# A change to a kernel

A Trainium2 kernel in raw Bass. Each change is traced through the code before it is run; then its result is given, and at the end why.

## The inputs

The reference program's inputs, by name, type and shape:

~~~text
L0_attn_hidden_states: float32 [2, 512, 512]
L0_attn_Wq: float32 [4096, 512]
L0_attn_Wk: float32 [1024, 512]
L0_attn_Wv: float32 [1024, 512]
L0_attn_Wo: float32 [512, 4096]
L0_attn_Wg: float32 [4096, 512]
L0_attn_Win: float32 [32, 512]
L0_attn_dt_bias: float32 [32]
L0_attn_A_log_bias: float32 [32]
L0_attn_gnorm_w: float32 [128]
L0_ffn_weight: float32 [512, 512]
L0_ffn_wscale: float32 [512, 1]
L0_ffn_wbias: float32 [512, 1]
L0_c: float32 [2, 512]
L0_wmod: float32 [512, 3072]
L1_attn_wq: float32 [512, 512]
L1_attn_bq: float32 [512]
L1_attn_wk: float32 [512, 128]
L1_attn_bk: float32 [128]
L1_attn_wv: float32 [512, 128]
L1_attn_bv: float32 [128]
L1_ffn_W_res: float32 [16, 512]
L1_ffn_W_pre: float32 [4, 512]
L1_ffn_W_post: float32 [4, 512]
L1_ffn_H_res_base: float32 [4, 4]
L1_ffn_H_pre_base: float32 [4]
L1_ffn_H_post_base: float32 [4]
L1_ffn_gate: float32 [1]
L1_ffn_W_branch: float32 [128, 128]
L1_c: float32 [2, 512]
L1_wmod: float32 [512, 3072]
~~~

## The kernel

This version passes the check below. Parts that the changes do not touch are left out, as marked.

~~~python
import numpy as np
import concourse.bass as bass
from concourse import mybir
from contextlib import ExitStack
F32 = mybir.dt.float32
F32R = mybir.dt.float32r
BF16 = mybir.dt.bfloat16
ALU = mybir.AluOpType
ACTF = mybir.ActivationFunctionType
AX = mybir.AxisListType
B, L, HID = 2, 512, 512
H, KVH, D, CH = 32, 8, 128, 128
NT = B * L // 128
NG = KVH * B
NSLOT = NG * 4
# ... lines 16 to 20 left out
    def up(self, *event):
        if Sig.numbering:
            assert event not in self.at, event
            self.n += self.step
            self.at[event] = self.n
        return self.sem, self.step
# ... lines 27 to 34 left out
def bc(ap, axis, n):
    a = ap.unsqueeze(axis)
    shape = list(a.shape)
    shape[axis] = n
    return a.to_broadcast(shape)
# ... lines 40 to 45 left out
def build(nc, I, out, cst_w):
# ... lines 47 to 72 left out
    ve = sb("ve", [128, NT])
# ... lines 74 to 78 left out
    acc = sb("acc", [128, NT, 512])
# ... lines 80 to 149 left out
    mt = {}
    hh = [over(0, "hh0", [128, 4, 512]), over(8, "hh1", [128, 4, 512])]
# ... lines 152 to 158 left out
        mt[0, 2, b] = over(72 + 2 * b, f"mt02{b}", [128, 512])
        mt[0, 5, b] = over(76 + 2 * b, f"mt05{b}", [128, 512])
# ... lines 161 to 193 left out
        for n, blk in enumerate((2, 4, 3, 5)):
# ... lines 195 to 205 left out
    fs = {n_: sb(n_, s_) for n_, s_ in (
# ... lines 207 to 217 left out
    d_q = nc.dram_tensor("q_scr", (2, 2, 2, 2, 2, 64, 512), F32, kind="Internal").ap()
    d_k = nc.dram_tensor("k_scr", (2, 2, 128, 512), F32, kind="Internal").ap()
    d_g = nc.dram_tensor("g_scr", (2, 128, 128), F32, kind="Internal").ap()
# ... lines 221 to 235 left out
    d_mt = {(blk, b): dma_sig(f"d_mt{blk}{b}") for blk in range(6) for b in range(2)}
# ... lines 237 to 242 left out
    v_fw, v_fT, v_res, v_ln, v_hl, v_ffn, v_aw, v_qkv, v_part, v_pt, v_nm, v_mx, v_out = [sig(n) for n in
        ("v_fw", "v_fT", "v_res", "v_ln", "v_hl", "v_ffn", "v_aw", "v_qkv", "v_part", "v_pt", "v_nm", "v_mx", "v_out")]
    v_gt, v_lg, v_sk, v_hp, v_mix, v_rot = [sig(n) for n in ("v_gt", "v_lg", "v_sk", "v_hp", "v_mix", "v_rot")]
# ... lines 246 to 249 left out
    a_gt, a_ss, a_hc, a_sk, a_hp, a_xs, a_br, a_mix = [sig(n) for n in
        ("a_gt", "a_ss", "a_hc", "a_sk", "a_hp", "a_xs", "a_br", "a_mix")]
    g_head, g_rope, g_dec, g_xc, g_stm, g_rs = [sig(n) for n in ("g_head", "g_rope", "g_dec", "g_xc", "g_stm", "g_rs")]
    g_x, g_ln, g_vp, g_rot, g_mix, g_rr, g_pre = [sig(n) for n in ("g_x", "g_ln", "g_vp", "g_rot", "g_mix", "g_rr", "g_pre")]
# ... lines 254 to 287 left out
        return (b, grp - 1) if grp else (b - 1, 7)
    def wide(ap):
        return ap.rearrange("p (n q h r) -> p h n r q", q=8, h=2, r=8)
    def inner(ap):
        return ap.rearrange("p (n r q) -> p n r q", r=8, q=8)
    def key_cols(ap):
# ... lines 294 to 299 stand in the diff
        return n % 2, n
    def unit_before(n):
        n -= 2
        return (n // 3, (2, 0, 1)[n % 3]) if n >= 0 else None
    def col(of, b, c, k):
        return colv[:, "fa".index(of), b, c, k:k + 1]
    def by_rows(x):
        return x.rearrange("p t i j -> p (t i) j")
    def by_cols(x):
        return x.rearrange("p t i j -> p t j i")
    class Stages:
# ... lines 311 to 322 left out
        def spin(self):
            self.nspin += 1
            return (4, 5, 6)[(self.nspin - 1) % 3]
# ... lines 326 to 328 left out
        def swap(self, key):
            self.ropes.append(key)
            n = len(self.ropes) - 1
            return n % 2, self.ropes[n - 2] if n > 1 else None
        def nothing(self, *a):
            pass
# ... lines 335 to 341 stand in the diff
        project = rope = sigmoid = copy_v = split_tile = send_tile = mod_product = mod_row = nothing
        def send(self, queue="sp"):
            k = self.sent
            self.sent += 1
            if k < len(plan):
                self.send_tile(k, queue)
# ... lines 348 to 368 left out
        def mod_block(self):
            bk, m = self.bank(), self.nmod
            self.nmod += 1
            layer, blk = plan[self.nsplit][1]
# ... lines 373 to 376 left out
            self.mod_row(m, layer, blk, bk, self.nsplit - 1)
            self.drain[bk] = v_mod(m, "copy")
    class Tensor(Stages):
# ... lines 380 to 388 left out
        def head_cols(self):
# ... lines 390 to 395 left out
            mm.then_inc(*p_head.up("cols"))
        def h_turn(self, b, k):
# ... lines 398 to 400 left out
            if bk == 0:
                pe.wait_ge(*v_head("cols"))
# ... lines 403 to 521 left out
        def loop_end(self):
            last = NSLOT - 1
            self.drain[bS], self.drain[bY], self.drain[bC] = v_Sd(last), v_norm("yn", last), v_st(last - 1)
            self.drain[bO] = v_acc(last)
        def w_turn(self, k, bk):
# ... lines 527 to 533 left out
        def turn_h(self, of, b, k, bk, z_, prev):
# ... lines 535 to 542 left out
        def by_token(self, i, hi, lo, width, bk, buf):
            pe, c, sl = self.e, 0, slice(i % 4 * 128, i % 4 * 128 + 128)
# ... lines 545 to 549 left out
        def ffn(self, i, bk):
# ... lines 551 to 597 left out
        def vproj(self, b, j):
# ... lines 599 to 605 left out
            o, sl = banks[6][:, j * 128:(j + 1) * 128], slice(j * 128, (j + 1) * 128)
# ... lines 607 to 642 left out
        def scores_b(self, b, qd, kt, pr, g, bk):
            pe, p = self.e, 2 * qd + pr
            if kt == 0 and pr == 0 and g == 0:
# ... lines 646 to 648 left out
            pe.matmul(banks[bk], k_[64 * g:64 * g + 50, p // 4, kt * 128:(kt + 1) * 128], q_[64 * g:64 * g + 50, p % 8, :], start=True,
                      stop=True).then_inc(*p_b.up(b, qd, kt, pr, g))
            self.drain[bk] = a_exp(b, qd, kt, pr, g)
        def pv(self, b, qd, kt):
            pe = self.e
            pe.wait_ge(*a_exp(b, qd, kt, 1, 1))
            if kt == 0:
                pe.wait_ge(*self.drain[7])
            for u in range(4):
                mm = pe.matmul(banks[7][32 * u:32 * u + 32, :], vps[b][:, kt, qd // 2 + 4 * (u // 2), :], Pb[kt % 2][:, u, :],
                               start=(kt == 0), stop=(kt == 3))
            mm.then_inc(*p_pv.up(b, qd, kt))
            self.drain[7] = a_oS(b, qd)
        def out2(self, b, qd, bk):
            pe = self.e
            pe.wait_ge(*a_oS(b, qd))
            pe.wait_ge(*self.drain[bk])
            for i in range(4):
                mm = pe.transpose(banks[bk][:, i * 128:(i + 1) * 128], oS[:, i * 128:(i + 1) * 128], ident)
            mm.then_inc(*p_oT.up(b, qd))
# ... lines 669 to 675 stand in the diff
            mm.then_inc(*p_lg.up("T", i))
            self.drain[bk] = a_hc(i)
        def logits(self, i, bk):
            pe, sl = self.e, slice(i % 2 * 128, i % 2 * 128 + 128)
            pe.wait_ge(*a_hc(i))
            if i == 0:
                pe.wait_ge(*d_r("rw"))
            pe.wait_ge(*self.drain[bk])
            for k in range(4):
                mm = pe.matmul(banks[bk][:, 0:24], hT4[:, k, sl], rwt[:, k, :], start=(k == 0), stop=(k == 3))
            mm.then_inc(*p_lg.up("l", i))
            self.drain[bk] = v_lg(i)
        def rest1(self, i):
# ... lines 689 to 691 left out
            pe.transpose(banks[z_][:, 0:128], xp[z_][:, :], ident).then_inc(*p_br.up("T", i))
        def rest2(self, i):
            pe, z_ = self.e, i % 2
            pe.wait_ge(*a_br("T", i))
            pe.matmul(banks[z_][:, 128:256], xpT[z_][:, :], wbr[:, :], start=True, stop=True).then_inc(*p_br.up("y", i))
            self.drain[z_] = a_br("y", i)
        def col_turn(self, bk):
# ... lines 699 to 703 left out
    class Vector(Stages):
        def silu(self):
            ve = self.e
            ve.wait_ge(*a_head("tanh"))
            ve.tensor_scalar(sc_raw[:, :], sc_raw[:, :], 0.5, None, ALU.mult).then_inc(*v_head.up("half"))
            ve.wait_ge(*v_head("half"))
# ... lines 710 to 713 left out
        def x_stats(self, b):
            ve = self.e
            for i in range(4 * b, 4 * b + 4):
                ve.wait_ge(*d_x[i]("x"))
                ve.bn_stats(bst[:, i, :], acc[:, i, :]).then_inc(*v_head.up("bs", i))
# ... lines 719 to 721 left out
                ve.tensor_scalar(ve_(i), mv[:, i, 1:2], 1e-5, None, ALU.add).then_inc(*v_head.up("ve", i))
# ... lines 723 to 726 left out
        def head_cols(self):
            ve = self.e
            ve.wait_ge(*p_head("cols"))
            ve.tensor_copy(colm[:, :, :, :].rearrange("p j k b -> p (j k b)"), banks[0][:, 0:16]).then_inc(*v_head.up("cols"))
        def h_rows(self, i):
# ... lines 732 to 734 left out
            ve.tensor_scalar(hb[i][:, :], acc[:, i, :], mv[:, i, 0:1], rs[:, i:i + 1], ALU.subtract, ALU.mult).then_inc(*v_head.up("hn", i))
        def h_mod(self, b, k):
            ve, bk, sl = self.e, hbank[b][k], slice(b * 512, (b + 1) * 512)
            if (b, k) in act_full:
                ve.wait_ge(*a_head("hF", b, k))
            else:
                ve.wait_ge(*a_head("hhi", b, k))
                ve.wait_ge(*p_head("hT", 0, 3))
                ve.wait_ge(*v_head("cols"))
# ... lines 744 to 746 left out
            ve.tensor_tensor(hTl[:, k, sl], hb[k][:, :], hTh[:, k, sl].bitcast(F32), ALU.subtract).then_inc(*v_head.up("hlo", b, k))
        def win_split(self):
# ... lines 749 to 752 left out
            ve.tensor_tensor(winl[:, :, :], winr[:, :, :], winh[:, :, :].bitcast(F32), ALU.subtract).then_inc(*v_head.up("winl"))
# ... lines 754 to 808 left out
        def gcols(self):
# ... lines 810 to 815 left out
            ve.tensor_tensor(bhn(ww), banks[7][:, 0:256], bhn(gcol), ALU.subtract).then_inc(*v_dt.up("tot"))
# ... lines 817 to 820 left out
        def split_tile(self, k, kind, h):
# ... lines 822 to 824 left out
            ve.tensor_tensor(lo, raw[k % NRAW][:, :], hi.bitcast(F32), ALU.subtract).then_inc(*v_wl.up(k))
# ... lines 826 to 838 left out
        def mod_row(self, m, layer, blk, bk, k):
# ... lines 840 to 847 left out
            if blk in (2, 5):
# ... lines 849 to 855 left out
                ve.scalar_tensor_tensor(out=d[:, :], in0=d[:, :], scalar=2.0, in1=modt[:, :], op0=ALU.mult, op1=ALU.subtract).then_inc(*v_mod.up(m, "row"))
# ... lines 857 to 863 left out
        def norm_a(self, s):
            ve = self.e
            ve.wait_ge(*a_sq(s))
            ve.tensor_reduce(ssm[:, :], sq[:, :, :], AX.X, ALU.add).then_inc(*v_norm.up("ssm", s))
# ... lines 868 to 871 left out
        def norm_b(self, s):
# ... lines 873 to 876 left out
            ve.tensor_tensor(yn[:, :, :], quad(banks[bY][:, :]), bc(rsm[:, :], 2, 128), ALU.mult).then_inc(*v_norm.up("yn", s))
# ... lines 878 to 888 left out
        def fold_a(self, s):
# ... lines 890 to 895 left out
            ve.tensor_tensor(yTl[:, :, :], yF[:, :, :], yTh[:, :, :].bitcast(F32), ALU.subtract).then_inc(*v_yl.up(s))
        def fold_b(self, s):
            ve, i = self.e, 4 * (s // 4 % 2) + s % 4
            ve.wait_ge(*p_o(s))
            if s < 8:
                ve.tensor_copy(acc[:, i, :], banks[bO][:, :]).then_inc(*v_acc.up(s))
            else:
                ve.tensor_tensor(acc[:, i, :], acc[:, i, :], banks[bO][:, :], ALU.add).then_inc(*v_acc.up(s))
        def w_values(self, part):
# ... lines 905 to 910 left out
            elif part < 3:
# ... lines 912 to 914 left out
                ve.scalar_tensor_tensor(out=b, in0=a, scalar=0.0, in1=b, op0=ALU.is_lt, op1=ALU.subtract).then_inc(*v_fw.up("sign", part))
# ... lines 916 to 920 left out
        def w_turn(self, k, bk):
            ve = self.e
            ve.wait_ge(*a_fT(k))
            ve.tensor_tensor(fTl[:, k, :], banks[bk][:, :], fTh[:, k, :].bitcast(F32), ALU.subtract).then_inc(*v_fT.up(k))
        def residual(self, of, i):
            ve, b = self.e, i // 4
            if of == "f":
                ve.wait_ge(*v_acc(56 + i))
                ve.wait_ge(*d_mt[2, b](0))
                ve.tensor_tensor(acc[:, i, :], acc[:, i, :], mt[0, 2, b][:, :], ALU.mult).then_inc(*v_res.up(of, i))
            else:
                h_ = hh[b][:, i % 4, :]
# ... lines 933 to 940 stand in the diff
            ve.bn_aggr(mv[:, i, :], bst[:, i, :]).then_inc(*v_ln.up(of, "ba", i))
            ve.wait_ge(*v_ln(of, "ba", i))
            ve.tensor_scalar(nmean[:, i:i + 1], mv[:, i, 0:1], -1.0, None, ALU.mult).then_inc(*v_ln.up(of, "nm", i))
            ve.tensor_scalar(ve_(i), mv[:, i, 1:2], 1e-5, None, ALU.add).then_inc(*v_ln.up(of, "ve", i))
        def scaled_rows(self, i):
            ve, b = self.e, i // 4
            h_ = hh[b][:, i % 4, :]
# ... lines 948 to 953 stand in the diff
            ve.tensor_tensor(hT2l[b][:, k, :], hF[z_][:, :], hT2h[b][:, k, :].bitcast(F32), ALU.subtract).then_inc(*v_hl.up(of, b, k))
        def ffn(self, i, bk):
            ve, b = self.e, i // 4
            ve.wait_ge(*p_ffn(i))
            ve.wait_ge(*d_mt[5, b](0))
            ve.tensor_tensor(xin[i][:, :], banks[bk][:, :], mt[0, 5, b][:, :], ALU.mult).then_inc(*v_ffn.up(i))
        def conv(self, part):
            ve = self.e
            if part < 8:
                half, k = part // 4, part % 4
                ve.wait_ge(*a_aw(part))
                inc = v_aw.up("q") if part == 7 else v_aw.up("q", part)
                ve.tensor_tensor(inner(aql[:, half, k, :]), wide(aqr[:, k, :])[:, half, :, :, :], inner(aqh[:, half, k, :]).bitcast(F32),
                                 ALU.subtract).then_inc(*inc)
            elif part == 8:
                ve.wait_ge(*a_aw("k", 2))
                ve.tensor_tensor(kwl[:, 0, :, :, :].rearrange("p k h x -> p (k h x)"), kp[:, :, :, :].rearrange("p k h x -> p (k h x)"),
                                 kwh[:, 0, :, :, :].rearrange("p k h x -> p (k h x)").bitcast(F32), ALU.subtract)
                for h in range(2):
                    v = ve.tensor_tensor(kwl[:, 1, :, h, :], kp[:, :, 1 - h, :], kwh[:, 1, :, h, :].bitcast(F32), ALU.subtract)
                v.then_inc(*v_aw.up("k"))
            else:
                ve.wait_ge(*a_aw("v"))
                ve.tensor_tensor(vwl[:, :, :], akr[:, :, 128:256], vwh[:, :, :].bitcast(F32), ALU.subtract).then_inc(*v_aw.up("v"))
        def bias(self, part, bk):
# ... lines 979 to 982 left out
            ve.tensor_tensor(ab2l[:, :], ab1[:, 640:768], ab2h[:, :].bitcast(F32), ALU.subtract).then_inc(*v_aw.up("b"))
        def prod_u(self, b, u):
# ... lines 985 to 989 left out
            if prev:
                last = 0 if prev[1] == 2 else 1
                ve.wait_ge(*a_part(*prev, last))
                ve.wait_ge(*v_part(*prev, last))
            todo = ((0, cosT2), (1, sinT2)) if u == 2 else ((0, cosT2), (1, sinT2), (0, sinT2), (1, cosT2))
            for m, (n, tab) in enumerate(todo):
# ... lines 996 to 999 left out
        def comb(self, b, u):
# ... lines 1001 to 1005 left out
            ve.tensor_tensor(t_[0][0:64, :], t_[0][0:64, :], t_[1][0:64, :], ALU.subtract).then_inc(*v_rot.up(b, u, 0))
            ve.tensor_tensor(t_[0][64:128, :], t_[0][64:128, :], t_[1][64:128, :], ALU.add).then_inc(*v_rot.up(b, u, 1))
        def low(self, b, u):
            ve, (z_, n_) = self.e, unit_buf(b, u)
            t_, h_, prev = prods[b][z_], hls[z_], unit_before(n_)
# ... lines 1011 to 1014 left out
            for n in range(1 if u == 2 else 2):
                ve.wait_ge(*a_part(b, u, n))
                ve.tensor_tensor(h_[2 + n][:, :], t_[2 * n][:, :], h_[n][:, :].bitcast(F32), ALU.subtract).then_inc(*v_part.up(b, u, n))
        def pass_a(self, b, p, i):
# ... lines 1019 to 1021 left out
            ve.tensor_reduce(nm[:, b, i, p:32:16], pairs[z_][:, :].rearrange("p (g t) -> p g t", g=2), AX.X, ALU.max,
                             negate=True).then_inc(*v_nm.up(b, p, i))
        def max_part(self, b, qd, part, bk):
# ... lines 1025 to 1031 left out
            elif part == 1:
                ve.wait_ge(*v_mx(b, qd, 0))
                ve.tensor_tensor(nmp[:, :, :, 1, :], v, nmp[:, :, :, 0, :].bitcast(F32), ALU.subtract).then_inc(*v_mx.up(b, qd, 1))
        def out2(self, b, qd, bk):
            ve = self.e
            tv = banks[bk].rearrange("p (i g q d) -> p i g q d", i=4, g=2, q=2)
            ov = hh[b][:, :, :].rearrange("p i (g q d) -> p i g q d", g=2, q=16)
            ve.wait_ge(*p_oT(b, qd))
            ve.reciprocal(rd[:, :, :], banks[bk].rearrange("p (i u d) -> p i u d", i=4, u=4)[:, :, :, 16]).then_inc(*v_out.up("r", b, qd))
            ve.wait_ge(*v_out("r", b, qd))
            for g in range(2):
                inc = v_out.up("o", b, qd) if g else v_out.up("o0", b, qd)
                ve.tensor_tensor(ov[:, :, g, 2 * qd:2 * qd + 2, :], tv[:, :, g, :, 0:16], bc(rd[:, :, 2 * g:2 * g + 2], 3, 16), ALU.mult).then_inc(*inc)
        def gates(self):
# ... lines 1046 to 1049 left out
            ve.tensor_scalar(gtc[:, 3:4], gtc[:, 2:3], -1.0, 1.0, ALU.mult, ALU.add).then_inc(*v_gt.up("rest"))
        def rms(self, i):
            ve, ss = self.e, fs["ss"][:, i:i + 1]
            ve.wait_ge(*a_ss(i))
            ve.tensor_scalar(ss, ss, 1.0 / 512, 1.1920929e-07, ALU.mult, ALU.add).then_inc(*v_lg.up("ss", i))
        def logits(self, i, bk):
            ve, F, j = self.e, fs, i
            ve.wait_ge(*p_lg("l", i))
            ve.wait_ge(*g_rr("rms", i))
            ve.scalar_tensor_tensor(out=F["lg"][:, j, :], in0=banks[bk][:, 0:24], scalar=F["r"][:, j:j + 1], in1=rbc[:, :],
                                    op0=ALU.mult, op1=ALU.add).then_inc(*v_lg.up(i))
        def sk_scale(self, c, k):
# ... lines 1062 to 1090 stand in the diff
            ve.wait_ge(*v_sk("sk", k - 1))
            if part == 0:
                ve.tensor_tensor(c.H, c.T, bc(c.bv, 2, 4), ALU.mult).then_inc(*v_sk.up("sk", k))
            elif part == 1:
                ve.wait_ge(*v_gt("rest"))
                ve.tensor_scalar(c.H, c.H, gtc[:, 2:3], None, ALU.mult).then_inc(*v_sk.up("sk", k))
# ... lines 1097 to 1110 stand in the diff
            ve.reciprocal(hs_, hs_).then_inc(*v_hp.up(b, "inv"))
            ve.wait_ge(*v_hp(b, "inv"))
            ve.tensor_tensor(hp, hp, bc(hs_, 3, 4), ALU.mult).then_inc(*v_hp.up(b, "hp"))
        def mix(self, i, k, n):
            ve, b, j = self.e, i // 4, i % 4
            xs = hh[b][:, j, :].rearrange("p (n c) -> p n c", n=4)
            if k == 0:
                ve.wait_ge(*a_mix("o", i, 2))
                ve.wait_ge(*v_sk("sk", "H"))
            else:
                ve.wait_ge(*v_mix(i, k - 1, n))
            ve.scalar_tensor_tensor(out=mixed_at(i, n), in0=xs[:, k, :], scalar=fs["H"][:, i, n, k:k + 1],
                                    in1=mixed_at(i, n), op0=ALU.mult, op1=ALU.add).then_inc(*v_mix.up(i, k, n))
        def close(self, i):
            ve = self.e
            ve.wait_ge(*v_mix(i, 3, 2))
            ve.wait_ge(*d_mt[5, i // 4](1))
            ve.tensor_tensor(mixed[i][:, 0:384], banks[(i + 2) % 8][:, 0:384], mt[1, 5, i // 4][:, 0:384], ALU.mult).then_inc(*v_mix.up("close", i))
    class Scalar(Stages):
# ... lines 1130 to 1133 left out
        def load_x(self, i):
            if i >= 4:
                self.e.dma_start(acc[:, i, :], x_in[i]).then_inc(*d_x[i].up("x"))
# ... lines 1137 to 1146 left out
        def h_mod(self, b, k):
            ac, bk, sl = self.e, hbank[b][k], slice(b * 512, (b + 1) * 512)
            ac.wait_ge(*p_head("hT", b, k))
            ac.wait_ge(*v_head("cols"))
            ac.activation(hTh[:, k, sl], banks[bk][:, :], ACTF.Identity, bias=colm[:, 0, k, b:b + 1],
# ... lines 1152 to 1233 left out
        def w_turn(self, k, bk):
# ... lines 1235 to 1237 left out
        def norm(self, of, i):
            ac, b = self.e, i // 4
            ac.wait_ge(*g_rr(of, i))
            if of == "a":
                ac.wait_ge(*p_ht("f", b, 3))
            ac.activation(hh[b][:, i % 4, :], acc[:, i, :], ACTF.Identity, bias=nmr[:, i:i + 1], scale=rs[:, i:i + 1]).then_inc(*a_n.up(of, i))
        def turn_h(self, of, b, k, bk, z_, prev):
# ... lines 1245 to 1264 left out
        def conv(self, part):
            ac = self.e
            if part < 8:
                half, k = part // 4, part % 4
# ... lines 1269 to 1271 left out
                ac.activation(inner(aqh[:, half, k, :]), wide(aqr[:, k, :])[:, half, :, :, :], ACTF.Copy).then_inc(*a_aw.up(part))
# ... lines 1273 to 1294 left out
        def high(self, b, u):
            ac, (z_, n_) = self.e, unit_buf(b, u)
            t_, h_, prev = prods[b][z_], hls[z_], unit_before(n_)
# ... lines 1298 to 1303 left out
            for n in range(1 if u == 2 else 2):
                ac.wait_ge(*(v_rot(b, u, 1) if u == 2 else g_rot(b, u, n)))
                ac.activation(h_[n][:, :], t_[2 * n][:, :], ACTF.Copy).then_inc(*a_part.up(b, u, n))
# ... lines 1307 to 1314 left out
        def scores_b(self, b, qd, kt, pr, g, bk):
            ac = self.e
            w = (b * 8 + qd) * 4 + kt - 2
            ac.wait_ge(*p_b(b, qd, kt, pr, g))
            if pr == 0 and g == 0 and w >= 0:
                ac.wait_ge(*p_pv(w // 32, w // 4 % 8, w % 4))
            ac.activation(Pb[kt % 2][:, 2 * g + pr, :], banks[bk], ACTF.Exp, scale=0.25).then_inc(*a_exp.up(b, qd, kt, pr, g))
# ... lines 1322 to 1324 left out
            if (b, qd) != (0, 0):
                ac.wait_ge(*p_oT(*before(b, qd)))
            ac.activation(oS[:, :], banks[7], ACTF.Copy).then_inc(*a_oS.up(b, qd))
        def gates(self):
            ac = self.e
            ac.wait_ge(*d_r("rw"))
# ... lines 1331 to 1337 stand in the diff
                          accum_out=fs["ss"][:, i:i + 1]).then_inc(*a_ss.up(i))
        def turn_l(self, i, bk):
            ac = self.e
            ac.wait_ge(*p_lg("T", i))
            if i >= 2:
                ac.wait_ge(*p_lg("l", i - 2))
            ac.activation(hT4[:, :, i % 2 * 128:i % 2 * 128 + 128], quad(banks[bk]), ACTF.Copy).then_inc(*a_hc.up(i))
        def sk_exp(self, c, k, dst):
            ac = self.e
            ac.wait_ge(*v_sk("sk", k - 1))
            ac.activation(dst, c.W, ACTF.Exp).then_inc(*a_sk.up("sk", k))
        def sk_ln(self, c, k, v, after):
# ... lines 1350 to 1356 stand in the diff
        def scaled(self, i, n):
            ac, b, j, z_ = self.e, i // 4, i % 4, i % 2
            xs = hh[b][:, j, :].rearrange("p (n c) -> p n c", n=4)
            if n == 0:
                ac.wait_ge(*v_hp(b, "hp"))
                if z_ in self.prod_free:
                    ac.wait_ge(*self.prod_free[z_])
            ac.activation(prod[z_][:, n, :], xs[:, n, :], ACTF.Copy, scale=fs["hp"][:, i, 0, n:n + 1]).then_inc(*a_xs.up(i, n))
        def pre(self, i):
            self.prod_free[i % 2] = g_pre("x", i)
        def rest1(self, i):
            ac, z_ = self.e, i % 2
            ac.wait_ge(*p_br("T", i))
            if i >= 2:
                ac.wait_ge(*p_br("y", i - 2))
            ac.activation(xpT[z_][:, :], banks[z_][:, 0:128], ACTF.Copy).then_inc(*a_br.up("T", i))
# ... lines 1373 to 1376 left out
        def rest3(self, i, m):
            ac = self.e
            ac.wait_ge(*a_br("y", i))
            if i == 0 and m == 0:
                ac.wait_ge(*v_lg(NT - 1))
            ac.activation(mixed_at(i, m), yb[i][:, :], ACTF.Copy, scale=fs["hp"][:, i, 1, m:m + 1]).then_inc(*a_mix.up("o", i, m))
        def aside(self, i, k):
            ac, b, j, z_ = self.e, i // 4, i % 4, k % 2
            xs = hh[b][:, j, :].rearrange("p (n c) -> p n c", n=4)
            ac.wait_ge(*v_sk("sk", "H"))
            ac.wait_ge(*self.prod_free[z_])
            ac.activation(prod[z_][:, 3, :], xs[:, k, :], ACTF.Copy, scale=fs["H"][:, i, 3, k:k + 1]).then_inc(*a_mix.up("x", i, k))
            self.prod_free[z_] = g_mix(i, k)
        def col_turn(self, bk):
# ... lines 1391 to 1393 left out
    class Pool(Stages):
# ... lines 1395 to 1397 left out
        def x_stats(self, b):
            po, sl = self.e, slice(4 * b, 4 * b + 4)
            po.wait_ge(*v_head("ve", 4 * b + 3))
            po.wait_ge(*g_head("nh"))
            po.tensor_tensor(rs[:, sl], ve[:, sl], neghalf[:, 0:4], ALU.pow).then_inc(*g_head.up("rs", b))
        def rope(self, kind, t, n, bk, j, prev):
            po, s_ = self.e, sw[j]
            dst = qT[t % 2][:, n, :] if kind == "q" else kT[t % 2][:, :]
# ... lines 1406 to 1413 left out
            po.tensor_tensor(dst, tt1[j][:, :], s_[:, :], ALU.add).then_inc(*g_rope.up("add", kind, t, n))
        def prep(self, s):
# ... lines 1416 to 1421 left out
            po.tensor_tensor(dec[:, :, :], gb[s % 2][:, :, :], bc(gcol[:, t % 2, heads(t), n], 2, 128), ALU.subtract).then_inc(*g_dec.up("sub", s))
            po.wait_ge(*g_dec("sub", s))
            po.affine_select(out=dec[:, :, :], in_=dec[:, :, :], compare_op=ALU.is_ge, fill=NEG, base=0, pattern=[[0, 4], [1, 128]],
                             channel_multiplier=-1).then_inc(*g_dec.up("aff", s))
        def prep2(self, s, parts=("xc", "xd", "qt")):
            po, t, n = self.e, s // 4, s % 4
            v4 = bc(vtok[t % 2][:, n, :], 1, 4)
            for part in parts:
                if part == "xc":
# ... lines 1431 to 1435 left out
                    po.tensor_tensor(xc[:, :, :], v4, bc(dtc[:, t % 2, heads(t), n], 2, 128), ALU.mult).then_inc(*g_xc.up("xc", s))
                elif part == "xd" and n < 3:
# ... lines 1438 to 1441 left out
                    po.tensor_tensor(xdd[:, :, :], v4, bc(cxd[:, t % 2, heads(t), n], 2, 128), ALU.mult).then_inc(*g_xc.up("xd", s))
# ... lines 1443 to 1446 left out
        def state(self, s):
            po = self.e
            if s % 4 in (1, 2):
                po.wait_ge(*p_y(s))
                po.wait_ge(*v_st(s - 1))
                po.tensor_tensor(st[:, :, :], st[:, :, :], bc(gb[s % 2][:, :, 127], 2, 128), ALU.mult).then_inc(*g_stm.up(s))
# ... lines 1453 to 1457 left out
            po.tensor_tensor(rsm[:, :], msm[:, :], neghalf[:, 0:4], ALU.pow).then_inc(*g_rs.up(s))
        def residual(self, of, i):
            po, b = self.e, i // 4
            po.wait_ge(*v_res(of, i))
            if of == "f":
                po.wait_ge(*d_x[i]("xin"))
# ... lines 1464 to 1469 stand in the diff
            po.tensor_tensor(rs[:, i:i + 1], ve[:, i:i + 1], neghalf[:, 0:1], ALU.pow).then_inc(*g_rr.up(of, "rs", i))
# ... lines 1471 to 1476 stand in the diff
            po.tensor_tensor(h_, h_, mt[1, 3, b][:, :], ALU.add).then_inc(*g_ln.up("h", i))
        def ffn(self, i, bk):
            po = self.e
            po.wait_ge(*v_ffn(i))
            po.tensor_tensor(acc[:, i, :], acc[:, i, :], xin[i][:, :], ALU.add).then_inc(*g_x.up("a", i))
        def memsets(self, b):
# ... lines 1483 to 1490 left out
        def tables(self, part, bk):
# ... lines 1492 to 1494 left out
            src = (lcos, lsin)[part].rearrange("p (j r) -> p j r", r=8)
            if part == 0:
                po.wait_ge(*g_rope("add", "q", 15, 3))
            for j in range(4):
                p = po.tensor_copy(rep_[part][:, j, :].rearrange("p (n r q) -> p n r q", r=8, q=8), bc(bc(src[:, j, :], 2, 8), 1, 2))
# ... lines 1500 to 1521 left out
        def comb(self, b, u):
# ... lines 1523 to 1527 left out
            po.tensor_tensor(t_[0][:, :], t_[0][:, :], t_[1][:, :], ALU.subtract).then_inc(*g_rot.up(b, u, 0))
# ... lines 1529 to 1539 left out
        def rms(self, i):
            po, F, j = self.e, fs, i
            po.wait_ge(*v_lg("ss", i))
            po.tensor_tensor(F["r"][:, j:j + 1], F["ss"][:, j:j + 1], neghalf[:, 0:1], ALU.pow).then_inc(*g_rr.up("rms", i))
        def pre(self, i):
# ... lines 1545 to 1549 left out
            if i >= 2:
                po.wait_ge(*p_br("T", i - 2))
            po.tensor_tensor(xp[z_][:, :], p_[:, 0, :], p_[:, 1, :], ALU.add).then_inc(*g_pre.up("x", i))
        def aside(self, i, k):
# ... lines 1554 to 1558 left out
            if k == 3:
                po.wait_ge(*g_mix(i, 3))
                po.wait_ge(*d_mt[5, i // 4](1))
                po.tensor_tensor(mixed_at(i, 3), mixed_at(i, 3), mt[1, 5, i // 4][:, 384:512], ALU.mult).then_inc(*g_mix.up(i, "scaled"))
        def close(self, i):
# ... lines 1564 to 1566 left out
            po.tensor_tensor(acc[:, i, :], acc[:, i, :], mixed[i][:, :], ALU.add).then_inc(*g_mix.up("close", i))
    class Sync(Stages):
# ... lines 1569 to 1573 left out
        def load_x(self, i):
            if i < 4:
                self.e.dma_start(acc[:, i, :], x_in[i]).then_inc(*d_x[i].up("x"))
        def head_loads(self):
            sp, src = self.e, I["wmod0"].rearrange("(k p) n -> p k n", p=128)
            for j in range(2):
                sp.dma_start(stg[j][:, :, :], src[:, :, j * 512:(j + 1) * 512]).then_inc(*d_stg[j].up("in"))
# ... lines 1581 to 1592 left out
        def load_gb(self, s):
# ... lines 1594 to 1603 left out
            src = d_g[t % 2].rearrange("(h n) t -> h n t", n=4)[heads(t), n, :].partition_broadcast(128)
# ... lines 1605 to 1661 left out
        def stow(self, b, u):
            sp, (z_, n_) = self.e, unit_buf(b, u)
            h_ = hls[z_]
# ... lines 1665 to 1670 left out
            for n in range(2):
                sp.wait_ge(*a_part(b, u, n))
                for m in range(2):
                    src = h_[n][64 * m:64 * m + 64, :].bitcast(F32)
                    sp.dma_start(d_q[b, u, 0, m, n], src).then_inc(*(d_dh[b, u].up("hi") if n and m else d_dh[b, u].up(n, m)))
            for n in range(2):
                sp.wait_ge(*v_part(b, u, n))
                for m in range(2):
                    src = h_[2 + n][64 * m:64 * m + 64, :].bitcast(F32)
                    sp.dma_start(d_q[b, u, 1, m, n], src).then_inc(*(d_dr[b, u].up("lo") if n and m else d_dr[b, u].up(n, m)))
        def place_k(self, b):
# ... lines 1682 to 1684 left out
            for s_ in (0, 2, 1):
                for g in range(2):
                    r0, last = 64 * g + 16 * s_, s_ == 1 and g == 1
                    src = d_k[b, s_ % 2].rearrange("(y x) t -> y x t", x=8)[:, 4 * g:4 * g + 4, :]
                    sp.dma_start(ksTs[b][r0:r0 + 16, :, :].bitcast(F32), src).then_inc(*(d.up("all") if last else d.up(s_, g)))
        def place_q(self, b, u, m):
            sp, d = self.e, d_pl[b, u] if m == 0 else d_pm[b, u]
            for s_ in range(3):
                sp.wait_ge(*(d_dr[b, u]("lo") if s_ == 2 else d_dh[b, u]("hi")))
                src = d_q[b, u, s_ // 2, m].rearrange("h (r q) t -> (h r) (q t)", q=8)
                dst = qsTs[b][m][64 * u + 16 * s_:64 * u + 16 * s_ + 16, :, :].bitcast(F32)
                sp.dma_start(dst, src).then_inc(*d.up("all" if s_ == 2 else s_))
        def load_mods(self, blocks):
# ... lines 1698 to 1723 left out
    class Stream:
# ... lines 1725 to 1732 left out
        def rest(self):
            while self.step():
                pass
    def stream(E, make, *a):
        return Stream(make(E, *a), sum(1 for _ in make(Stages(None), *a)))
# ... lines 1738 to 1743 left out
    def merged(a, b):
        na, nb = a.left, b.left
        def steps():
            k = 0
            for i in range(na):
                a.step()
                yield
                while k * na < (i + 1) * nb and k < nb:
                    b.step()
                    k += 1
                    yield
            while b.step():
                yield
        return Stream(steps(), na + nb)
    def joined(*parts):
        def steps():
            for p in parts:
                while p.step():
                    yield
        return Stream(steps(), sum(p.left for p in parts))
# ... lines 1764 to 1852 left out
    def last_folds(E):
        last = NSLOT - 1
# ... lines 1855 to 1904 left out
        for part in range(4, 8):
# ... lines 1906 to 1936 left out
    def pass_a_line(E):
        for Q in range(16):
            k = 0
            for p in (2 * (Q % 8), 2 * (Q % 8) + 1):
                for i in range(4):
                    E.pass_a(Q // 8, p, i)
                    if Q and k in (0, 1, 3):
                        part = min(k, 2)
                        E.max_part((Q - 1) // 8, (Q - 1) % 8, part, E.spin() if part == 2 else None)
                    k += 1
                    yield
        for part in range(3):
            E.max_part(1, 7, part, E.spin() if part == 2 else None), (yield)
    def head(E, b):
        i0 = 4 * b
        for j in range(7):
            if j < 4:
                E.residual("h", i0 + j), (yield)
            if 1 <= j < 5:
                E.moments("h", i0 + j - 1), (yield)
            if 2 <= j < 6:
                E.norm("h", i0 + j - 2), (yield)
            if j >= 3:
                E.scaled_rows(i0 + j - 3), (yield)
        for j in range(6):
            if j < 4:
                E.square(i0 + j), (yield)
            if j >= 2:
                E.logits(i0 + j - 2, E.spin()), (yield)
# ... lines 1966 to 2009 stand in the diff
        for j in range(7):
            for n in range(4):
                if j < 4:
                    E.scaled(i0 + j, n), (yield)
                if n == 0 and 1 <= j < 5:
                    E.rest1(i0 + j - 1), (yield)
# ... lines 2016 to 2062 left out
    def layer0_loop(E):
        first_pieces(E)
        first_slot(E)
        for s in range(1, NSLOT - 4):
# ... lines 2067 to 2099 left out
            if s == NSLOT - 6:
                E.w_values(0)
            if s == NSLOT - 5:
                E.w_values(1), E.w_values(2)
# ... lines 2104 to 2107 left out
    def attentions(E, line, pending):
        def scored(Q, kt):
            b, qd = Q // 8, Q % 8
            E.scores_b(b, qd, kt, 0, 0, E.spin()), E.scores_b(b, qd, kt, 0, 1, E.spin())
            line.step()
            if Q > 8 or Q == 8 and kt > 2:
                pending.step()
            E.scores_b(b, qd, kt, 1, 0, E.spin())
            line.step()
            if Q > 8 or Q == 8 and kt > 2:
                pending.step()
            E.scores_b(b, qd, kt, 1, 1, E.spin())
        def spread(Q):
            if Q == 0:
                E.place_k(1)
            elif Q < 5:
                E.place_q(1, (Q - 1) % 2, (Q - 1) // 2)
            elif Q == 5:
                E.r_loads()
            elif Q < 8:
                E.load_mods((2, 4) if Q == 6 else (3, 5))
# ... lines 2129 to 2132 left out
        for Q in range(16):
            b, qd = Q // 8, Q % 8
            if Q == 7:
                E.gates()
            for kt in range(4):
                if kt < 3:
                    scored(Q, kt + 1)
                elif Q < 15:
                    scored(Q + 1, 0)
# ... lines 2142 to 2149 stand in the diff
        layer0_head(E)
        layer0_loop(E)
        middle(E)
        line = stream(E, pass_a_line)
        parts(E, 0, line)
        parts(E, 1, line)
# ... lines 2156 to 2163 stand in the diff
    for cls in (Scalar, Sync, Tensor, Vector, Pool):
        story(cls(Idle()))
    Sig.numbering = False
    block = ctx.enter_context(nc.Block())
    @block.sync
    def _(e):
        story(Sync(e))
    @block.tensor
# ... lines 2172 to 2183 left out
def _tables():
# ... lines 2185 to 2187 left out
    c, s = np.cos(ang).astype(f).T, np.sin(ang).astype(f).T
# ... lines 2189 to 2200 left out
def _layout(a):
    a = {k: np.asarray(v) for k, v in a.items()}
    c = np.stack([a["L0_c"], a["L1_c"]])
    m = {
# ... lines 2205 to 2207 left out
        "wo": a["L0_attn_Wo"].T.reshape(32, 128, 512),
# ... lines 2209 to 2222 left out
def kernel(**inputs):
# ... lines 2224 to 2227 left out
    I = {k[3:]: nc.dram_tensor(k, v.shape, mybir.dt.from_np(v.dtype), kind="ExternalInput").ap() for k, v in arrays.items()}
# ... lines 2229 to 2232 left out
~~~

## The check

Each version is built for the chip and then run in the instruction-level simulator with its race detector on. The run must end, and the outputs must be finite and agree with the reference within bounds. A version can fail by a data race, a semaphore race, a deadlock, NaN or inf, wrong values, a read of memory that it has not written, or a refusal by the build. The simulator fills memory that was never written with NaN and refuses most reads of bytes that still belong to an earlier tile.

## Change 1, to the kernel above

~~~diff
--- before.py
+++ after.py
@@ -294,6 +294,12 @@
         return ap.rearrange("p (g c h r) -> p h r g c", g=2, h=2, r=8)
     def mixed_at(i, n):
         return (banks[(i + 2) % 8] if n < 3 else mixed[i])[:, n * 128:(n + 1) * 128]
+    def h_rows_at(i):
+        return v_ln("h", "d", i) if i in (5, 7) else g_ln("h", i)
+    def most(t):
+        return t.rearrange("p (g c) -> p g c", g=2)[:, :, 0:224]
+    def last(t):
+        return t.rearrange("p i (g c) -> p i g c", g=2)[:, :, :, 224:256]
     unit_banks = ((0, 1), (2, 3), (4, 5))
     def unit_buf(b, u):
         n = 3 * b + (1, 2, 0)[u]
@@ -335,7 +341,7 @@
         load_consts = silu = load_x = x_stats = head_loads = head_row = head_cols = load_tabs = h_rows = h_turn = h_mod = nothing
         win_split = win = z_turn = gate = gsum = gcols = state_cols = loop_end = nothing
         turn_k = turn_v = prep = prep_exp = prep2 = scores = outputs = norm_a = norm_pow = norm_b = state = fold_a = fold_b = nothing
-        load_gb = start_loads = w_values = w_turn = residual = moments = norm = turn_h = ffn = load_mods = a_weights = scaled_rows = col_turn = nothing
+        load_gb = start_loads = w_values = w_turn = residual = residual_most = residual_last = moments = norm = turn_h = ffn = load_mods = a_weights = scaled_rows = col_turn = nothing
         memsets = proj = vproj = prod_u = comb = high = low = stow = place_k = place_q = key_ones = tables = key_cols_ = conv = bias = pass_a = max_part = scores_b = pv = out1 = out2 = nothing
         r_loads = gates = square = rms = turn_l = logits = mix_y = scaled = pre = rest1 = rest2 = rest3 = nothing
         aside = mix = close = end = sk_scale = sk_max = sk_sub = sk_exp = sk_sum = sk_ln = sk_inv = sk_mul = sk_add = sk_h = nothing
@@ -669,7 +675,7 @@
             self.drain[bk] = v_out("o", b, qd)
         def turn_l(self, i, bk):
             pe = self.e
-            pe.wait_ge(*g_ln("h", i))
+            pe.wait_ge(*h_rows_at(i))
             pe.wait_ge(*self.drain[bk])
             for k in range(4):
                 mm = pe.transpose(banks[bk][:, k * 128:(k + 1) * 128], hh[i // 4][:, i % 4, k * 128:(k + 1) * 128], ident)
@@ -933,8 +939,23 @@
                 ve.wait_ge(*v_out("o", b, 7))
                 ve.wait_ge(*d_mt[2, b](1))
                 ve.tensor_tensor(h_, h_, mt[1, 2, b][:, :], ALU.mult).then_inc(*v_res.up(of, i))
+        def residual_most(self, i):
+            ve, b = self.e, i // 4
+            h_ = most(hh[b][:, i % 4, :])
+            ve.wait_ge(*v_out("o", b, 6))
+            ve.wait_ge(*d_mt[2, b](1))
+            ve.tensor_tensor(h_, h_, most(mt[1, 2, b][:, :]), ALU.mult).then_inc(*v_res.up("most", i))
+        def residual_last(self, b):
+            ve, a_, h_ = self.e, last(acc[:, 4 * b:4 * b + 4, :]), last(hh[b][:, :, :])
+            m_ = mt[1, 2, b][:, :].rearrange("p (g c) -> p g c", g=2)[:, :, 224:256]
+            ve.wait_ge(*v_out("o", b, 7))
+            ve.tensor_tensor(h_, h_, bc(m_, 1, 4), ALU.mult).then_inc(*v_res.up("last", b))
+            ve.wait_ge(*v_res("last", b))
+            ve.tensor_tensor(a_, a_, h_, ALU.add).then_inc(*v_res.up("sum", b))
         def moments(self, of, i):
             ve = self.e
+            if of == "h" and i >= 4:
+                ve.wait_ge(*v_res("sum", 1))
             ve.wait_ge(*g_x(of, i))
             ve.bn_stats(bst[:, i, :], acc[:, i, :]).then_inc(*v_ln.up(of, "bs", i))
             ve.wait_ge(*v_ln(of, "bs", i))
@@ -948,6 +969,10 @@
             ve.wait_ge(*a_n("h", i))
             ve.wait_ge(*d_mt[4, b](1))
             ve.tensor_tensor(h_, h_, mt[1, 4, b][:, :], ALU.mult).then_inc(*v_ln.up("h", "c", i))
+            if i in (5, 7):
+                ve.wait_ge(*v_ln("h", "c", i))
+                ve.wait_ge(*d_mt[3, b](1))
+                ve.tensor_tensor(h_, h_, mt[1, 3, b][:, :], ALU.add).then_inc(*v_ln.up("h", "d", i))
         def turn_h(self, of, b, k, bk, z_, prev):
             ve = self.e
             ve.wait_ge(*a_hh("F", of, b, k))
@@ -1062,29 +1087,35 @@
             ve, lr = self.e, fs["lg"][:, :, 0:16].rearrange("p t (i j) -> p t i j", i=4)
             ve.wait_ge(*v_lg(NT - 1))
             ve.tensor_scalar(c.W, lr, float(1.0 / np.float32(0.1)), None, ALU.mult).then_inc(*v_sk.up("sk", k))
-        def sk_max(self, c, k, cols):
+        def sk_max(self, c, k, cols, after):
+            ve = self.e
+            ve.wait_ge(*after)
+            ve.tensor_reduce(c.m if cols else c.mf, by_cols(c.W) if cols else by_rows(c.W), AX.X, ALU.max).then_inc(*v_sk.up("sk", k))
+        def sk_sum(self, c, k, src, cols, *after):
+            ve = self.e
+            for event in after:
+                ve.wait_ge(*event)
+            ve.tensor_reduce(c.m if cols else c.mf, by_cols(src) if cols else by_rows(src), AX.X, ALU.add).then_inc(*v_sk.up("sk", k))
+        def sk_sub(self, c, k, cols, read=None):
             ve = self.e
             ve.wait_ge(*v_sk("sk", k - 1))
-            ve.tensor_reduce(c.m if cols else c.mf, by_cols(c.W) if cols else by_rows(c.W), AX.X, ALU.max).then_inc(*v_sk.up("sk", k))
-        def sk_sum(self, c, k, src, cols, after):
-            ve = self.e
-            ve.wait_ge(*after)
-            ve.tensor_reduce(c.m if cols else c.mf, by_cols(src) if cols else by_rows(src), AX.X, ALU.add).then_inc(*v_sk.up("sk", k))
-        def sk_sub(self, c, k, cols, after):
-            ve = self.e
-            ve.wait_ge(*after)
+            if read:
+                ve.wait_ge(*a_sk("sk", read))
             ve.tensor_tensor(c.W, c.W, bc(c.m, 2 if cols else 3, 4), ALU.subtract).then_inc(*v_sk.up("sk", k))
         def sk_inv(self, c, k, dst):
             ve = self.e
             ve.wait_ge(*v_sk("sk", k - 1))
             ve.reciprocal(dst, c.m).then_inc(*v_sk.up("sk", k))
-        def sk_mul(self, c, k, dst, v, cols):
+        def sk_mul(self, c, k, dst, v, cols, made=None):
             ve = self.e
             ve.wait_ge(*v_sk("sk", k - 1))
+            if made:
+                ve.wait_ge(*a_sk("sk", made))
             ve.tensor_tensor(dst, c.P, bc(v, 2 if cols else 3, 4), ALU.mult).then_inc(*v_sk.up("sk", k))
-        def sk_add(self, c, k, v, cols, after):
-            ve = self.e
-            ve.wait_ge(*after)
+        def sk_add(self, c, k, v, cols, *after):
+            ve = self.e
+            for event in after:
+                ve.wait_ge(*event)
             ve.tensor_tensor(c.W, c.W, bc(v, 2 if cols else 3, 4), ALU.add).then_inc(*v_sk.up("sk", k))
         def sk_h(self, c, k, part):
             ve = self.e
@@ -1097,14 +1128,16 @@
             else:
                 dg = c.H.rearrange("p t i j -> p t (i j)")[:, :, 0:16:5]
                 ve.tensor_scalar(dg, dg, gtc[:, 3:4], None, ALU.add).then_inc(*v_sk.up("sk", "H"))
-        def mix_y(self, b):
+        def mix_y(self, b, part):
             ve, sl = self.e, slice(4 * b, 4 * b + 4)
             hp, hs_ = fs["hp"][:, sl, :, :], fs["hs"][:, sl, :]
-            ll = fs["lg"][:, sl, 16:24].rearrange("p t (s n) -> p t s n", s=2)
-            ve.wait_ge(*v_lg(4 * b + 3))
-            ve.tensor_reduce(hs_, ll, AX.X, ALU.max).then_inc(*v_hp.up(b, "max"))
-            ve.wait_ge(*v_hp(b, "max"))
-            ve.tensor_tensor(hp, ll, bc(hs_, 3, 4), ALU.subtract).then_inc(*v_hp.up(b, "sub"))
+            if part == 0:
+                ll = fs["lg"][:, sl, 16:24].rearrange("p t (s n) -> p t s n", s=2)
+                ve.wait_ge(*v_lg(4 * b + 3))
+                ve.tensor_reduce(hs_, ll, AX.X, ALU.max).then_inc(*v_hp.up(b, "max"))
+                ve.wait_ge(*v_hp(b, "max"))
+                ve.tensor_tensor(hp, ll, bc(hs_, 3, 4), ALU.subtract).then_inc(*v_hp.up(b, "sub"))
+                return
             ve.wait_ge(*a_hp(b))
             ve.tensor_reduce(hs_, hp, AX.X, ALU.add).then_inc(*v_hp.up(b, "sum"))
             ve.wait_ge(*v_hp(b, "sum"))
@@ -1331,7 +1364,7 @@
             ac.activation(gtc[:, 1:2], gtc[:, 0:1], ACTF.Tanh, scale=0.5).then_inc(*a_gt.up("tanh"))
         def square(self, i):
             ac = self.e
-            ac.wait_ge(*g_ln("h", i))
+            ac.wait_ge(*h_rows_at(i))
             if i:
                 ac.wait_ge(*a_ss(i - 1))
             ac.activation(junk[:, :], hh[i // 4][:, i % 4, :], ACTF.Square,
@@ -1350,7 +1383,9 @@
             ac = self.e
             ac.wait_ge(*after)
             ac.activation(v, v, ACTF.Ln).then_inc(*a_sk.up("sk", k))
-        def mix_y(self, b):
+        def mix_y(self, b, part):
+            if part:
+                return
             ac, hp = self.e, fs["hp"][:, 4 * b:4 * b + 4, :, :]
             ac.wait_ge(*v_hp(b, "sub"))
             ac.activation(hp, hp, ACTF.Exp).then_inc(*a_hp.up(b))
@@ -1464,6 +1499,11 @@
                 po.tensor_tensor(acc[:, i, :], acc[:, i, :], xin[i][:, :], ALU.add).then_inc(*g_x.up(of, i))
             else:
                 po.tensor_tensor(acc[:, i, :], acc[:, i, :], hh[b][:, i % 4, :], ALU.add).then_inc(*g_x.up(of, i))
+        def residual_most(self, i):
+            po, b = self.e, i // 4
+            a_ = most(acc[:, i, :])
+            po.wait_ge(*v_res("most", i))
+            po.tensor_tensor(a_, a_, most(hh[b][:, i % 4, :]), ALU.add).then_inc(*g_x.up("h", i))
         def moments(self, of, i):
             po = self.e
             po.wait_ge(*v_ln(of, "ve", i))
@@ -1471,6 +1511,8 @@
             po.wait_ge(*g_rr(of, "rs", i))
             po.tensor_tensor(nmr[:, i:i + 1], nmean[:, i:i + 1], rs[:, i:i + 1], ALU.mult).then_inc(*g_rr.up(of, i))
         def scaled_rows(self, i):
+            if i in (5, 7):
+                return
             po, b, h_ = self.e, i // 4, hh[i // 4][:, i % 4, :]
             po.wait_ge(*v_ln("h", "c", i))
             po.wait_ge(*d_mt[3, b](1))
@@ -1966,44 +2008,63 @@
             if 1 <= j < 5:
                 E.turn_l(i0 + j - 1, E.spin()), (yield)
                 E.rms(i0 + j - 1), (yield)
+    def last_head(E):
+        E.residual_last(1)
+        for i in range(4, 8):
+            E.moments("h", i), E.norm("h", i)
+        for i in range(4, 8):
+            E.scaled_rows(i)
+        for i in range(4, 8):
+            E.square(i)
+            E.turn_l(i, E.spin())
+            E.rms(i)
+            if i > 4:
+                E.logits(i - 1, E.spin())
+        E.logits(7, E.spin())
     class Sink:
         W, P, T, H = (fs[x][:, :, :, :] for x in "WPTH")
         m, av, bv = (fs[x][:, :, :] for x in "mab")
         mf = m.rearrange("p t i -> p (t i)")
     def sinkhorn(E):
-        c, k = Sink, 0
-        E.sk_scale(c, k), (yield)
-        for cols in (False, True):
-            E.sk_max(c, k + 1, cols), (yield)
-            E.sk_sub(c, k + 2, cols, v_sk("sk", k + 1)), (yield)
-            E.sk_exp(c, k + 3, c.T), (yield)
-            E.sk_sum(c, k + 4, c.T, cols, a_sk("sk", k + 3)), (yield)
-            E.sk_ln(c, k + 5, c.m, v_sk("sk", k + 4)), (yield)
-            k += 6
-            E.sk_sub(c, k, cols, a_sk("sk", k - 1)), (yield)
-        for blk, cnt in enumerate((17, 16, 16)):
-            k += 1
-            E.sk_exp(c, k, c.P), (yield)
-            for it in range(cnt):
-                if it > 0:
-                    k += 1
-                    E.sk_mul(c, k, c.T, c.bv, True), (yield)
-                E.sk_sum(c, k + 1, c.T if it else c.P, False, v_sk("sk", k) if it else a_sk("sk", k)), (yield)
-                E.sk_inv(c, k + 2, c.av), (yield)
-                E.sk_mul(c, k + 3, c.T, c.av, False), (yield)
-                E.sk_sum(c, k + 4, c.T, True, v_sk("sk", k + 3)), (yield)
-                k += 5
-                E.sk_inv(c, k, c.bv), (yield)
-            if blk < 2:
-                E.sk_ln(c, k + 1, c.av, v_sk("sk", k)), (yield)
+        c = Sink
+        E.sk_scale(c, 0), (yield)
+        E.sk_max(c, 1, False, v_sk("sk", 0)), (yield)
+        E.sk_sub(c, 2, False), (yield)
+        E.sk_exp(c, 3, c.T), (yield)
+        E.sk_max(c, 4, True, v_sk("sk", 2)), (yield)
+        E.sk_sub(c, 5, True, 3), (yield)
+        E.sk_exp(c, 6, c.P), (yield)
+        E.sk_sum(c, 7, c.T, False, a_sk("sk", 3), v_sk("sk", 5)), (yield)
+        E.sk_inv(c, 8, c.av), (yield)
+        k = 8
+        for half in range(2):
+            if half:
+                E.sk_exp(c, k + 1, c.P), (yield)
+                E.mix_y(1, 1)
+                E.sk_sum(c, k + 2, c.P, False, a_sk("sk", k + 1)), (yield)
+                E.sk_inv(c, k + 3, c.av), (yield)
+                k += 3
+            for it in range(25):
+                if it:
+                    E.sk_mul(c, k + 1, c.T, c.bv, True), (yield)
+                    E.sk_sum(c, k + 2, c.T, False, v_sk("sk", k + 1)), (yield)
+                    E.sk_inv(c, k + 3, c.av), (yield)
+                    k += 3
+                E.sk_mul(c, k + 1, c.T, c.av, False, None if it or half else 6), (yield)
+                E.sk_sum(c, k + 2, c.T, True, v_sk("sk", k + 1)), (yield)
+                E.sk_inv(c, k + 3, c.bv), (yield)
+                k += 3
+            if half == 0:
+                E.sk_ln(c, k + 1, c.av, v_sk("sk", k - 2)), (yield)
                 E.sk_ln(c, k + 2, c.bv, v_sk("sk", k)), (yield)
-                E.sk_add(c, k + 3, c.av, False, a_sk("sk", k + 2)), (yield)
+                E.mix_y(1, 0)
+                E.sk_add(c, k + 3, c.av, False, a_sk("sk", k + 1)), (yield)
+                E.sk_add(c, k + 4, c.bv, True, v_sk("sk", k + 3), a_sk("sk", k + 2)), (yield)
                 k += 4
-                E.sk_add(c, k, c.bv, True, v_sk("sk", k - 1)), (yield)
         for part in range(3):
             E.sk_h(c, k + 1 + part, part), (yield)
     def mixes(E, b):
-        E.mix_y(b)
+        E.mix_y(b, 0), E.mix_y(b, 1)
         yield
     def branch(E, b):
         i0 = 4 * b
@@ -2142,8 +2203,10 @@
                 E.pv(b, qd, kt)
                 if kt == 1:
                     spread(Q)
-                if kt == 1 and Q:
+                if kt == (1 if Q < 15 else 0) and Q:
                     E.out2(*before(b, qd), E.spin())
+                if Q == 15 and kt < 2:
+                    E.residual_most(4 + 2 * kt), E.residual_most(5 + 2 * kt)
             E.out1(b, qd)
         E.out2(1, 7, E.spin())
     def story(E):
@@ -2156,8 +2219,7 @@
         pending = joined(stream(E, head, 0), stream(E, mixes, 0))
         attentions(E, line, pending)
         pending.rest()
-        stream(E, head, 1).rest()
-        E.mix_y(1)
+        last_head(E)
         merged(stream(E, sinkhorn), joined(stream(E, branch, 0), stream(E, branch, 1))).rest()
         stream(E, finish).rest()
         E.end()
~~~

### Trace

1. The hunks, in order.
- New helpers `h_rows_at`, `most` (columns 0:224 of each 256-column half) and `last` (224:256).
- Base class: `residual_most` and `residual_last` added as `nothing`.
- Tensor `turn_l` and Scalar `square`: the wait on `g_ln("h", i)` becomes `h_rows_at(i)`, which is `v_ln("h","d",i)` for 5 and 7.
- Vector: `residual_most`, `residual_last` on `hh[1]`, `acc[:, 4:8]` and `mt[1,2,1]`; `moments` gains a wait; `scaled_rows` adds `mt[1,3,b]` for 5 and 7.
- Vector sinkhorn stages: new argument forms and waits over `fs` W, P, T, m, a, b.
- `mix_y(b, part)` is split on Vector and Scalar, touching `fs["hp"]`, `fs["hs"]`.
- Pool: `residual_most`; `scaled_rows` returns for 5 and 7.
- Generators: `last_head`, a new `sinkhorn`, and `mixes` calling both parts.
- `attentions`: at Q = 15 `out2` moves to kt 0, with `residual_most` at kt 0 and 1.
- `story`: `last_head(E)` replaces `head(1)` and `E.mix_y(1)`.

2. Column split. `out2` writes `ov[:, :, g, 2 * qd:2 * qd + 2, :]` with d = 16, so qd covers columns 32·qd to 32·qd+31 of each half. Values qd 0 to 6 give 0..223 and qd 7 gives 224..255. `most` and `last` match that, and `residual_most` waits `v_out("o", b, 6)`.

3. Does the moved `out2(1,6)` wait for something later? Tensor waits `a_oS(1,6)`, issued by `out1` at the end of Q = 14. Scalar's next `oS` write waits `p_oT(1,6)`, now issued at kt 0, before `out1(1,7)`. The spin bank carries its own `drain`. No cycle there. `residual_most` also needs `d_mt[2, 1](1)`. `load_mods((2, 4))` is called at Q 6, but its waits are left out.

4. `acc` ownership. Pool adds the `most` columns after `v_res("most", i)`; Vector adds the `last` columns after `v_res("last", 1)`. The byte ranges are disjoint. `moments` for i ≥ 4 waits both `v_res("sum", 1)` and `g_x("h", i)` before `bn_stats` reads whole rows. Scalar's `norm` then waits `g_rr("h", i)`, which follows Vector's `v_ln("h","ve",i)`, so the sum is visible and every read of `hh[1]` is over. `residual_last` reads `mt[1,2,1]` on the engine that already waited for it.

5. `scaled_rows` for 5 and 7: Vector multiplies ("c"), waits `v_ln("h","c",i)`, waits `d_mt[3, b](1)`, adds, and signals "d". The two printed readers that named `g_ln("h", i)` both use `h_rows_at`. For 4 and 6 Pool still signals `g_ln`. Closed by `v_ln("h", "d", i) if i in (5, 7)`.

6. `last_head` on banks. With a, b, c for the rotating spins: T4 a, T5 b, L4 c, T6 a, L5 b, T7 c, L6 a, L7 b. T6 waits `a_hc(4)` and T7 waits `v_lg(4)`. Vector's `logits(4)` follows only `rms(5)`, which needs `a_ss(5)`. `hT4` half 0 is rewritten for i = 6 after `p_lg("l", 4)`, issued before T6. All waits point backwards.

7. Sinkhorn data waits. Exp 3 reads W after `v_sk` 2; sub 5 rewrites W after `a_sk` 3. Sum 7 waits `a_sk` 3 and `v_sk` 5, so T is ready and m has been read. Mul 9 waits `v_sk` 8 and `a_sk` 6. `sk_ln` of `av` waits `v_sk(k - 2)`, the last multiply that reads `av`; `sk_ln` of `bv` waits `v_sk(k)`. The two adds wait `a_sk(k+1)` and `a_sk(k+2)`. Updates total 25 + 25 = 50, against one plus 17 + 16 + 16 before. The scaling is equivalent, because the column shift between T and P is absorbed by `bv`.

8. `mix_y` for b = 0: `mixes` calls parts 0 and 1 together. Vector signals "sub", Scalar does Exp, and Vector waits `a_hp(0)`. This is the old order.

9. `mix_y` for b = 1 now sits inside `sinkhorn`, which is merged with the branches. Is each part placed before its consumer? `scaled(i, 0)` on Scalar does `ac.wait_ge(*v_hp(b, "hp"))`, and that event comes from Vector's part 1. Yields of `sinkhorn`:
- preamble: scale, max, sub, exp, max, sub, exp, sum, inv = 9;
- half 0: 3 for it = 0 and 24 × 6 = 144, reaching step 156;
- ln is 157, ln 158, `mix_y(1, 0)` with add 159, add 160;
- half 1: exp 161, `mix_y(1, 1)` with sum 162, inv 163, then 147 more to 310;
- `sk_h` 3, total na = 313.

10. When does branch 1 begin? `merged` runs branch step k (from zero) as soon as `k * na < (i + 1) * nb`. With n yields per branch, nb = 2n, and the first step of branch 1 is k = n. The condition is 313·n < (i+1)·2·n, that is i+1 > 156.5, so i+1 = 157 whatever n is. The printed head of `branch` makes that step `E.scaled(i0 + j, n)` with j = 0, n = 0: `scaled(4, 0)`. A middle part of `branch` and the body of `Stream.step` are left out; the printed part of the body yields by j and n, not by b. Moving the start past step 162 would need branch 0 to hold over 51.4 % of the yields.

11. Scalar's queue there is therefore: `sk_ln` of `av` (157), `scaled(4, 0)` waiting `v_hp(1, "hp")`, `sk_ln` of `bv` (158), Exp of `mix_y(1, 0)` (159), `sk_exp` (161). The Trainium skill's PSUM page states that the ScalarE and VectorE queues are strict FIFO, so nothing behind the wait runs.

12. Vector's side. At 159 `mix_y(1, 0)` needs `v_lg(7)`, already given, and signals "sub"; the `av` add passes on `a_sk(k+1)`. The add at 160 waits `a_sk(k+2)`, the `bv` logarithm, which is queued behind `scaled(4, 0)`. Vector stops there and never reaches `mix_y(1, 1)` at 162. Even if it did, that part waits `a_hp(1)`, also queued behind `scaled(4, 0)`. So Scalar waits for Vector's `v_hp(1,"hp")` and Vector waits for Scalar's `a_sk(k+2)`. In the old code `E.mix_y(1)` came before `merged`, so no such cycle existed.

13. Weighing. The attention-tail moves, row split and sinkhorn waits close on printed lines. The one fault is the cycle of steps 10 to 12. It does not depend on timing and rests only on both branches having equal yield counts. No earlier race or refusal was found. The forecast is a deadlock between the Scalar and Vector queues in the merged sinkhorn, around the first stage of branch 1.

Verdict before the run: it deadlocks (chance of passing: 12 in 100).

### Result

The version deadlocked.

~~~text
DeadlockException: Deadlock detected!
simulate(): machine quiescent with 18 timeline(s) still parked — deadlock:
  core 0 I-1075: parked on SemWait { wait: SyncWait { sync_type: semaphore, id: 252, ant_name: Some("g_mix"), wait_mode: sem_ge_imm, wait_value: Some(11), wait_reg: None }, receive_overhead_ns: 0 }
  core 0 I-11698: parked on SemWait { wait: SyncWait { sync_type: semaphore, id: 237, ant_name: Some("a_sk"), wait_mode: sem_ge_imm, wait_value: Some(4), wait_reg: None }, receive_overhead_ns: 7 }
  core 0 I-14827: parked on SemWait { wait: SyncWait { sync_type: semaphore, id: 212, ant_name: Some("v_hp"), wait_mode: sem_ge_imm, wait_value: Some(10), wait_reg: None }, receive_overhead_ns: 4 }
[cut]
~~~

## Trying a fix

Steps 10 to 12 found it. `v_hp` 10 is b = 1's "hp", Scalar's wait in `scaled(4, 0)`; `a_sk` 4 is the `bv` logarithm, awaited by Vector's add. Both `mix_y` parts must precede step 157, so they move beside the first exponentials. `g_mix` 11 is likely downstream; the message is cut.

~~~diff
--- before.py
+++ after.py
@@ -2035,11 +2035,12 @@
         E.sk_sub(c, 5, True, 3), (yield)
         E.sk_exp(c, 6, c.P), (yield)
+        E.mix_y(1, 0)
         E.sk_sum(c, 7, c.T, False, a_sk("sk", 3), v_sk("sk", 5)), (yield)
         E.sk_inv(c, 8, c.av), (yield)
+        E.mix_y(1, 1)
         k = 8
         for half in range(2):
             if half:
                 E.sk_exp(c, k + 1, c.P), (yield)
-                E.mix_y(1, 1)
                 E.sk_sum(c, k + 2, c.P, False, a_sk("sk", k + 1)), (yield)
                 E.sk_inv(c, k + 3, c.av), (yield)
@@ -2058,5 +2059,4 @@
                 E.sk_ln(c, k + 1, c.av, v_sk("sk", k - 2)), (yield)
                 E.sk_ln(c, k + 2, c.bv, v_sk("sk", k)), (yield)
-                E.mix_y(1, 0)
                 E.sk_add(c, k + 3, c.av, False, a_sk("sk", k + 1)), (yield)
                 E.sk_add(c, k + 4, c.bv, True, v_sk("sk", k + 3), a_sk("sk", k + 2)), (yield)
~~~

Part 0 now follows exponential 6 and part 1 follows the ninth yield, long before `scaled(4, 0)` at step 157. Part 0 needs only `v_lg(7)`, issued by `last_head`; Scalar's Exp then needs "sub", and part 1 needs that Exp. The order of `v_hp` and `a_hp` is unchanged, and so are the 313 yields. The remaining risk is a fault in the later logarithms, second half or `finish`, which the deadlock hid; the printed sinkhorn waits close. Chance of passing: 86 in 100.

The patched version passed the check.

The run confirms that the patch cures the deadlock; the patched version was not run on a chip. It gives up the placement of both `mix_y` parts at the midpoint, and Vector now waits for `a_hp(1)` before its first scaling multiply. "Both `mix_y` parts must precede step 157" is too strong: starting branch 1 later would also serve, and with branch 1 starting at step 157 only part 0, whose Exp runs on Scalar, has to stand in front of `scaled(4, 0)`. Part 1 issues nothing on Scalar, so it need only precede Vector's add that waits for the `bv` logarithm. The printed code shows no second place to mend. No hunk was tested alone.

## Why change 1 failed

The deciding rule is in-order issue, which the Trainium skill's PSUM page gives as strict FIFO for ScalarE and VectorE; which wait stands in front comes from the order of the generators. In the passing kernel `E.mix_y(1)` stood before `merged`, so on Scalar the Exp of b = 1, and on Vector the instructions that signal `v_hp(1, "hp")`, stood in front of every branch stage and sinkhorn stage. A chip would hang as well (not run).

The trace in hindsight. The forecast was right. Steps 9 to 12 decided it, and their counts recount the same. Step 10 rested on the left-out middle of `branch` and the left-out body of `Stream.step`, and assumed equal yields per branch; the parked waits and the passing run bear its order out. Equal counts are more than the fault needs, so "rests only on" in step 13 is too strict, and step 162 in step 10 is not the limit. The cycle closes whenever branch 1 starts after step 158 or earlier. From step 159 on, Scalar's Exp for `mix_y(1, 0)` stands in front of `scaled(4, 0)`, and Vector reaches `mix_y(1, 1)` before it waits for the exponential of step 161. Branch 0 would have to hold at least 158 of 313 parts of the yields, about 50.5 %, for that. Step 3 left the waits of `load_mods` open; the patched version keeps the attention-tail edits, so its pass settles that too for the simulator. The trace named no second fault, and none showed.

To carry over. When a producer is moved inside a stream that is merged by proportion with its consumer's stream, compute the step at which each is issued on every in-order engine, and check that the consumer's wait does not precede what the producer still needs.
